# A change to a kernel

A Trainium2 kernel in raw Bass. Each change is traced through the code before it is run; then its result is given, and at the end why.

## The inputs

The reference program's inputs, by name, type and shape:

~~~text
x: float32 [2, 512, 1024]
ctx_4096: float32 [2, 1024, 1024]
g_xattn: float32 [2]
g_ffn: float32 [2]
L0_xattn_x1_scale: float32 [1]
L0_xattn_x1_zp: float32 [1]
L0_xattn_x2_scale: float32 [1]
L0_xattn_x2_zp: float32 [1]
L0_ffn_W_org: float32 [1024, 1024]
L0_ffn_lora_down: float32 [8, 1024, 64]
L0_ffn_lora_up: float32 [8, 64, 1024]
L0_ffn_lora_keys: float32 [8, 128]
L0_ffn_Wq: float32 [128, 1024]
L1_xattn_Wq: float32 [1024, 1024]
L1_xattn_Wk: float32 [1024, 256]
L1_xattn_Wv: float32 [1024, 256]
L1_xattn_Wo: float32 [1024, 1024]
L1_ffn_gate_w: float32 [1025, 3]
L1_ffn_gate_b: float32 [3]
L1_ffn_w1: float32 [3, 1024, 1024]
L1_ffn_b1: float32 [3, 1024]
L1_ffn_w2: float32 [3, 1024, 1024]
L1_ffn_b2: float32 [3, 1024]
~~~

## The kernel

This version passes the check below. Parts that the changes do not touch are left out, as marked.

~~~python
from contextlib import ExitStack
import numpy as np
import concourse.bass as bass
from concourse import mybir
F32 = mybir.dt.float32
BF16 = mybir.dt.bfloat16
I32 = mybir.dt.int32
ALU = mybir.AluOpType
ACT = mybir.ActivationFunctionType
AX = mybir.AxisListType
P = 128
B, S, D = 2, 512, 1024
SC = 1024
KT = D // P
TT = B * S // P
TB = S // P
HALF = 512
E_LORA, R_LORA, K_LORA = 8, 64, 128
ER = E_LORA * R_LORA
JT = ER // P
HEADS, KV_HEADS, HD = 32, 8, 32
REP = HEADS // KV_HEADS
KVD = KV_HEADS * HD
GROUPS = B * KV_HEADS
STEPS = REP * SC // P
EXPERTS, TOPK = 3, 2
SLOTS = B * TOPK
VISION = int(S * 0.3)
# ... lines 29 to 38 left out
CHUNKS = [("T", 0, k) for k in range(KT)] + [("T", 1, k) for k in range(4)]
for _k, _n in ((4, (0, 1)), (5, (2,)), (6, (3,)), (7, (4, 5))):
    CHUNKS += [("N", 0, n) for n in _n] + [("T", 1, _k)]
CHUNKS += [("N", *divmod(n, KT)) for n in range(6, B * KT)]
RING = 6
# ... lines 44 to 49 stand in the diff
Q_TURN = 14
Q_KEYS = 3
LEAD = 20
ROWS = REP * TB
TURN_AT = 16
ROW_LO_AT = 18
# ... lines 56 to 61 stand in the diff
    return range(count * (item - Q_S) // n, count * (item - Q_S + 1) // n) if item >= Q_S else range(0)
def scores_at(step):
    return range(step + STEPS + LEAD, min(step + STEPS + LEAD + 1, GROUPS * STEPS))
def s_bank(u):
    return (0, 1, 5 if u < STEPS + LEAD else 7)[u % 3]
def t_bank(g, t):
    return T_BANKS[(t + (g + 1 < GROUPS and t > TURN_AT)) % 3]
# ... lines 69 to 76 left out
def build(nc, x, ctx_nat, ctx_t, wts, lora_q, lora_keys, scalars, gate_w, w1, b1, w2, b2, out):
    with ExitStack() as ctx:
        def sb(name, shape, dt):
            return ctx.enter_context(nc.sbuf_tensor(name, shape, dt))
        def sem(name):
            return ctx.enter_context(nc.semaphore(name))
        X = sb("X", [P, TT * D], F32)
        XTh = sb("XTh", [P, KT * TT * P], BF16)
        XTl = sb("XTl", [P, KT * TT * P], BF16)
        R = [sb(f"R{i}", [P, KT * D], BF16) for i in range(6)]
        V = sb("V", [P, B * KT * KVD], F32)
# ... lines 88 to 99 left out
        tg = sb("tg", [P, 4], F32)
        qc = sb("qc", [P, 8], F32)
        stats = [sb(f"stats{i}", [P, 2, 6], F32) for i in range(2)]
# ... lines 103 to 108 stand in the diff
        lq = sb("lq", [P, B], F32)
        keys = sb("keys", [P, E_LORA], F32)
        coef = sb("coef", [1, 4, B * E_LORA], F32)
        coefs = sb("coefs", [1, B, 3], F32)
        cvec = sb("cvec", [P, B * JT], F32)
        mxp = [sb(f"mxp{i}", [P, REP, TB, 2], F32) for i in range(2)]
# ... lines 115 to 133 left out
        kv_h, kv_l = R[0][:, 0:half_r], R[0][:, half_r:]
        down_h, down_l = R[0][:, 0:half_r], R[0][:, half_r:]
        ct_h, ct_l = R[2], R[3]
# ... lines 137 to 142 left out
        CB = R[1][:, 0:half_r].bitcast(F32).rearrange("p (b n) -> p b n", b=B)
# ... lines 144 to 151 left out
        PB = [R[5 * (i // 2)][:, :].bitcast(F32)[:, (i % 2) * REP * S:(i % 2 + 1) * REP * S] for i in range(4)]
        QS = [R[1][:, i * REP * S:(i + 1) * REP * S] for i in range(3)]
        KS = [R[1][:, 3 * REP * S + i * SC:3 * REP * S + (i + 1) * SC] for i in range(2)] + [stage_c[1][:, 0:S].bitcast(BF16)]
        VS = [stage_c[1][:, S + i * KT * HD:S + (i + 1) * KT * HD] for i in range(2)]
        PS = [R[4][:, :].bitcast(F32)[:, i * REP * S:(i + 1) * REP * S] for i in range(2)] + [stage_pair[:, :]]
        o_raw = [stage_c[0][:, i * S:(i + 1) * S] for i in range(2)]
        p_sum = p_total[:, :]
        nat_h, nat_l = (xn[1][:, :].bitcast(BF16)[:, i * D:(i + 1) * D] for i in range(2))
        rec, onat = xn[1][:, 0:S], xn[1][:, S:]
        w1_h, w1_l, w2_h, w2_l = R[0], R[1], R[2], R[3]
        hid = R[5][:, :].bitcast(F32)
        b2b = xn[0]
        junk = V[:, 0:D // 2].bitcast(BF16)
        stage_e = stage_w + stage_c
# ... lines 166 to 171 stand in the diff
        w_in = [sem(f"w_in{i}") for i in range(RING_E)]
        c_in = [sem(f"c_in{i}") for i in range(RING)]
# ... lines 174 to 176 left out
        kv_first = sem("kv_first")
# ... lines 178 to 181 left out
        qc_step = sem("qc_step")
        tg_done = sem("tg_done")
        c_act = sem("c_act")
        c_clip = sem("c_clip")
        c_done = sem("c_done")
# ... lines 187 to 193 left out
        kv_step = sem("kv_step")
# ... lines 195 to 201 left out
        k_out = sem("k_out")
        cs_mm = sem("cs_mm")
        cb_done = sem("cb_done")
# ... lines 205 to 207 left out
        nat_mm = sem("nat_mm")
        x_up = sem("x_up")
# ... lines 210 to 245 left out
        ps_sum = [sem(f"ps_sum{i}") for i in range(2)]
        one_mm = sem("one_mm")
# ... lines 248 to 253 stand in the diff
        abs_done = sem("abs_done")
        lg_mm = sem("lg_mm")
# ... lines 256 to 275 left out
        def o_cols(g):
            b, kv = divmod(g, KV_HEADS)
            return slice(kv * D + b * S, kv * D + (b + 1) * S)
# ... lines 279 to 285 left out
        def _(sp):
# ... lines 287 to 291 left out
            def load_context(count):
                for _ in range(count):
                    n = loaded[0]
                    loaded[0] += 1
                    if n >= RING:
                        sp.wait_ge(c_done, n - RING + 1)
                    kind, b, k = CHUNKS[n]
                    sp.dma_start(ring[n % RING], (ctx_t if kind == "T" else ctx_nat)[b, k]).then_inc(c_in[n % RING], 16)
# ... lines 300 to 302 left out
            sp.dma_start(stage_w[0][:, 0:HALF], wts[0][:, 0:HALF]).then_inc(w_first, 16)
            load_context(1)
            sp.dma_start(stage_w[0][:, HALF:D], wts[0][:, HALF:D]).then_inc(w_in[0], 16)
# ... lines 306 to 322 left out
            def keys_out(b):
                sp.wait_ge(k_lo, 4 * (b + 1))
                for part, src in enumerate(kb[b]):
                    sp.dma_start(k_scr[b, part].rearrange("(c p) s -> p c s", c=2),
                                 src.rearrange("p (c s) -> p c s", c=2)).then_inc(k_out, 16)
            load_context(RING)
            keys_out(0)
            load_context(len(CHUNKS) - loaded[0])
# ... lines 331 to 334 left out
            sp.wait_ge(kv_step, KT * B)
# ... lines 336 to 339 left out
            sp.wait_ge(c_done, len(CHUNKS))
# ... lines 341 to 344 left out
            def queries_out(b, c):
                sp.wait_ge(q_lo, KT * b + c + 1)
                for part, src in enumerate((qb_h, qb_l)):
                    sp.dma_start(q_scr[c, bass.ds(b, 1), part].rearrange("o p s -> (o p) s"),
                                 src[:, (c % 4) * S:(c % 4 + 1) * S]).then_inc(q_out[c % 4], 16)
            def keys_in(g):
                b, kv = divmod(g, KV_HEADS)
                for row, part in ((0, 0), (32, 1), (64, 0)):
                    sp.dma_start(KS[g % 3][row:row + HD, :],
                                 k_scr[b, part, ds(kv, HD), :]).then_inc(qk_in[g % 3], 16)
            def queries_in(g):
                b, kv = divmod(g, KV_HEADS)
                for row, part in ((0, 0), (32, 0), (64, 1)):
                    sp.dma_start(QS[g % 3][row:row + HD, :].rearrange("p (h s) -> p h s", h=REP),
                                 q_scr[kv, b, part].rearrange("(h d) s -> d h s", h=REP)).then_inc(qk_in[g % 3], 16)
            def rows_in(g):
                sp.wait_ge(row_lo, g + 1)
# ... lines 362 to 367 stand in the diff
                keys_in(g)
            for item in range(B * KT):
# ... lines 370 to 377 left out
                    queries_in(item)
            for slot in range(4):
# ... lines 380 to 389 stand in the diff
                sp.reg_load(reg, idx[0:1, s:s + 1])
                return sp.snap(reg, min_val=0, max_val=EXPERTS - 1)
# ... lines 392 to 398 left out
            sp.wait_ge(o_lo, GROUPS)
            sp.wait_ge(st_mm, STEPS * GROUPS)
# ... lines 401 to 418 left out
            for s in range(SLOTS):
# ... lines 420 to 425 left out
                sp.dma_start(b2b[:, :], b2[bass.ds(e, 1), :].to_broadcast([P, D])).then_inc(b2_in, 16)
# ... lines 427 to 432 left out
        def _(pool):
# ... lines 434 to 439 left out
            def split(n, stage, hi, lo):
                pool.wait_ge(w_in[stage], 16 * ((n - stage) // 2 + 1) if isinstance(n, int) else 8 * n - 8 * stage + 16)
                pool.tensor_tensor(hi, stage_w[stage][:, :], zero[:, :].to_broadcast([P, D]), ALU.add).then_inc(wt_hi, 1)
# ... lines 443 to 450 left out
            for i in range(2):
                half = ds(i, HALF)
                pool.wait_ge((w_first, w_in[0])[i], 16)
                pool.tensor_tensor(kv_h[:, half], stage_w[0][:, half], zero[:, :].to_broadcast([P, HALF]),
                                   ALU.add).then_inc((kv_first, wt_hi)[i], 1)
                if i == 0:
                    pool.wait_ge(kv_first, 1)
                else:
                    pool.wait_ge(wt_hi, 1)
                pool.tensor_tensor(kv_l[:, half], stage_w[0][:, half], kv_h[:, half],
                                   ALU.subtract).then_inc((kv_first, wt_done)[i], 1)
# ... lines 462 to 467 stand in the diff
                    pool.wait_ge(x_row, t + 1)
                    xt = X[:, t * D:(t + 1) * D]
                    pool.tensor_tensor(xt, xt, CB[:, b, :], ALU.add).then_inc(x_pre, 1)
# ... lines 471 to 477 left out
            pool.tensor_tensor(lqw_h, LQW[:, :], zero[:, :].to_broadcast([P, KT * P]), ALU.add).then_inc(lqw_hi, 1)
# ... lines 479 to 482 left out
            pool.wait_ge(k_out, 64)
# ... lines 484 to 490 left out
            def stage_values(g):
# ... lines 492 to 494 left out
                src = V[:, b * KT * KVD:(b + 1) * KT * KVD].rearrange("p (t n) -> p t n", t=KT)
                pool.tensor_copy(VS[g % 2].rearrange("p (t n) -> p t n", t=KT), src[:, :, ds(kv, HD)]).then_inc(vs_done, 1)
            stage_values(0)
            stage_values(1)
            split_group("o", o_h, o_l)
# ... lines 500 to 506 stand in the diff
                pool.wait_ge(o_hi, g + 1)
                pool.tensor_tensor(XTl[:, cols], onat, XTh[:, cols], ALU.subtract).then_inc(o_lo, 1)
            for slot in range(4):
                pool.wait_ge(q_out[slot], 16 * 2 * B * KT // 4)
            for g in range(GROUPS):
                for j in range(KT // 2):
                    pool.wait_ge(exp_done, STEPS * g + 2 * REP * (j + 1))
                    if j == 3:
                        pool.wait_ge(ps_sum[0], 16 * (g + 1))
                    elif g > 0 and j == 1:
                        pool.wait_ge(ps_sum[1], 16 * g)
                    elif g > 0:
# ... lines 519 to 523 left out
                    if j == 0 and 1 <= g < GROUPS - 1:
# ... lines 525 to 529 left out
            for g in range(GROUPS - 2, GROUPS):
# ... lines 531 to 542 left out
        def _(pe):
            pe.wait_ge(madeb, 2)
            def triple(outs, ah, al, bh, bl, first, last):
                for a, bs in ((ah, bh), (ah, bl), (al, bh)):
                    for o, m in zip(outs, bs):
                        mm = pe.matmul(o, a, m, start=first and a is ah and bs is bh,
                                       stop=last and a is al)
                return mm
            def chunk_part(t, k, n0, n):
                return t[:, k * D + n0:k * D + n0 + n]
            def weight_part(t, k, n0, n):
                return t[:, k * HALF + n0:k * HALF + n0 + n]
            def keys_tile(b, k):
                for m in range(2):
# ... lines 557 to 573 stand in the diff
                    if b > 0 and k == 0 and t % 2 == 0:
                        pe.wait_ge((v_act, v_dve)[t // 4], t // 2 % 2 + 1)
                    for a, r in ((ct_h, kv_h), (ct_h, kv_l), (ct_l, kv_h)):
                        mm = pe.matmul(bank[4 + t // 2][:, (t % 2) * KVD:(t % 2 + 1) * KVD], chunk_part(a, k, t * P, P),
                                       weight_part(r, k, KVD, KVD), start=k == 0 and t % 2 == 0 and a is ct_h and r is kv_h,
                                       stop=False, skip_group_check=True)
                return mm
            def keys_values(b):
                for k in range(KT):
                    if b > 0 or k > 0:
# ... lines 584 to 590 stand in the diff
                        values_tile(b, k)
                        keys_tile(b, k).then_inc(kv_step, 1)
                    else:
                        keys_tile(b, k)
                        values_tile(b, k).then_inc(kv_step, 1)
# ... lines 596 to 599 left out
            def column_sums(b):
                for h in range(2):
                    for k in range(KT):
# ... lines 603 to 610 stand in the diff
                for k in range(KT):
                    mm = pe.transpose(bank[4 + k // 4][:, (k % 4) * P:(k % 4 + 1) * P], xn[par][:, k * P:(k + 1) * P],
                                      identf[:, :])
# ... lines 614 to 621 stand in the diff
                                       Q2[t // TB][:, k * D + h * HALF:k * D + (h + 1) * HALF],
                                       start=k == 0, stop=k == KT - 1)
                mm.then_inc(nat_mm, 1)
            def lora_query(b):
                pe.wait_ge(t_lo, 2 * TB * (b + 1))
                for k in range(KT):
                    r = slice(k * D + b * S, k * D + (b + 1) * S)
                    w = slice(k * P, (k + 1) * P)
                    mm = triple([bank[LQ_BANK[b]][:, :]], lqw_h[:, w], lqw_l[:, w], [XTh[:, r]], [XTl[:, r]],
                                k == 0, k == KT - 1)
                mm.then_inc(lq_mm, 1)
# ... lines 633 to 639 left out
            def lora_hidden(u):
                b, j = divmod(u, JT)
                for k in range(KT):
                    mm = triple([bank[H_BANK[u]][:, :]], down_h[:, k * ER + j * P:k * ER + (j + 1) * P],
                                down_l[:, k * ER + j * P:k * ER + (j + 1) * P],
                                [XTh[:, k * D + b * S:k * D + (b + 1) * S]], [XTl[:, k * D + b * S:k * D + (b + 1) * S]],
                                k == 0, k == KT - 1)
                mm.then_inc(h_mm, 1)
            pe.wait_ge(c_done, CHUNKS.index(("N", 0, KT - 1)) + 1)
            pe.wait_ge(v_dve, 4)
            pe.wait_ge(v_act, 4)
            column_sums(0)
            pe.wait_ge(k_lo, 8)
# ... lines 653 to 667 stand in the diff
            quantised_tile(TT - 1)
            turn_behind(TT - 3, 1)
            pe.wait_ge(const_in, 48)
# ... lines 671 to 673 left out
            pe.wait_ge(x_up, 2 * (TT - 1))
            lora_hidden(1)
            lora_spread(0)
            turn_behind(TT - 2, 0)
            pe.wait_ge(cv_done, 2)
            lora_hidden(2)
            turn_behind(TT - 1, 1)
            pe.wait_ge(h_lo, 1)
            lora_hidden(3)
            pe.wait_ge(x_up, 2 * TT)
# ... lines 684 to 693 left out
            def token_tile(m, t, par, w_h, w_l, lora):
                pe.wait_ge(x_up, 2 * (m - 1))
                outs = [bank[2 * par][:, :], bank[2 * par + 1][:, :]]
                for k in range(KT):
# ... lines 698 to 700 left out
                    mm = triple(outs, XTh[:, cols], XTl[:, cols],
                                [w_h[:, k * D + h * HALF:k * D + (h + 1) * HALF] for h in range(2)],
                                [w_l[:, k * D + h * HALF:k * D + (h + 1) * HALF] for h in range(2)],
                                k == 0, k == KT - 1 and not lora)
                if lora:
                    if isinstance(t, int) and t == 0:
                        pe.wait_ge(h_lo, B * JT)
                    for j in range(JT):
                        cols = bass.ds(j * D + t * P, P)
                        mm = triple(outs, HT_h[:, cols], HT_l[:, cols],
                                    [up_h[:, j * D + h * HALF:j * D + (h + 1) * HALF] for h in range(2)],
                                    [up_l[:, j * D + h * HALF:j * D + (h + 1) * HALF] for h in range(2)],
                                    False, j == JT - 1)
                mm.then_inc(nat_mm, 1)
# ... lines 715 to 718 left out
            def query_item(item, steps=()):
# ... lines 720 to 722 left out
                for k in range(KT):
# ... lines 724 to 729 left out
                    mm = triple([bank[Q_BANKS[item % 4]][:, :]], q_h[:, w], q_l[:, w], [XTh[:, r]], [XTl[:, r]],
                                k == 0, k == KT - 1)
                mm.then_inc(q_mm, 1)
# ... lines 733 to 742 left out
            pe.wait_ge(x_up, 4 * TT)
            def score_step(u):
# ... lines 745 to 748 left out
                pe.matmul(bank[s_bank(u)][:, :], QS[g % 3][0:96, h * S + qt * P:h * S + (qt + 1) * P],
                          KS[g % 3][0:96, kh * HALF:(kh + 1) * HALF], start=True, stop=True).then_inc(s_mm, 1)
# ... lines 751 to 755 left out
            def over_keys(out_bank, weights, probs, first, last):
                for h in range(REP):
                    mm = pe.matmul(out_bank[h * HD:(h + 1) * HD, :], weights, probs[:, h * S:(h + 1) * S],
# ... lines 759 to 775 left out
            def output_part(t, k, first, last):
# ... lines 777 to 780 left out
                for n in range(first, last):
                    h, i = n % 2, n // 2
                    mm = pe.matmul(outs[h], a[i][:, cols], b[i][:, k * D + h * HALF:k * D + (h + 1) * HALF],
                                   start=k == 0 and i == 0, stop=k == KT - 1 and i == 2)
                return mm
            def output_tile(t, gate_parts=range(0)):
                pe.wait_ge(x_up, 2 * (2 * TT + t - 1))
                for k in range(KT):
                    for n in range(6):
                        mm = output_part(t, k, n, n + 1)
# ... lines 791 to 794 left out
            def output_step(n):
# ... lines 796 to 800 left out
                mm = output_part(0, n // 6, n % 6, n % 6 + 1)
# ... lines 802 to 842 left out
            def gate_part(b, n):
# ... lines 844 to 850 left out
                mm = pe.matmul(bank[6][:, 2 * t * EXPERTS:2 * t * EXPERTS + count], (XTl if low else XTh)[:, cols],
# ... lines 852 to 871 left out
            def hidden_tile(s, b, f):
                pe.wait_ge(act_done, KT * s + (f - 3))
                for k in range(KT):
# ... lines 875 to 878 left out
                    mm = triple([bank[f % 4][:, :]], w1_h[:, w], w1_l[:, w], [XTh[:, cols]], [XTl[:, cols]],
# ... lines 880 to 884 left out
            def second_layer(s):
                for i in range(TB):
# ... lines 887 to 891 left out
                    for halves in ((0,), (1,)) if i == TB - 1 else ((0, 1),):
                        for f in range(KT):
# ... lines 894 to 897 left out
                            mm = triple([outs[h] for h in halves], HT_h[:, cols], HT_l[:, cols],
# ... lines 899 to 901 left out
                        mm.then_inc(b_half if halves == (0,) else b_mm, 1)
            def first_part(f, k):
                if k == 0 and f % 2 == 0:
                    pe.wait_ge(x_up, 6 * TT - 2 + f)
                w = slice(k * D + f * P, k * D + (f + 1) * P)
                mm = triple([bank[f][:, :]], w1_h[:, w], w1_l[:, w], [XTh[:, k * D:k * D + S]],
                            [XTl[:, k * D:k * D + S]], k == 0, k == KT - 1)
                if k == KT - 1:
                    mm.then_inc(a_mm, 1)
# ... lines 911 to 934 left out
        def _(act):
            act.dma_start(sc[:, :], scalars.to_broadcast([P, N_SC])).then_inc(sc_in, 16)
# ... lines 937 to 939 left out
            def chunk(n):
                kind, b, k = CHUNKS[n]
                act.wait_ge(c_in[n % RING], 16 * (n // RING + 1))
                if kind == "T":
                    if b == 1:
                        act.wait_ge(kv_step, k + 1)
                    act.activation(ct_h[:, k * D:(k + 1) * D], ring[n % RING], ACT.Copy).then_inc(c_act, 1)
                else:
                    act.activation(ring[n % RING], ring[n % RING], ACT.Identity, bias=sc[:, SC_Z2:SC_Z2 + 1],
                                   scale=rs2[:, 0:1]).then_inc(c_act, 1)
# ... lines 950 to 952 left out
            def scale_x(t):
                act.wait_ge(xn_done, t + 1)
                act.activation(xn[t % 2][:, :], xn[t % 2][:, :], ACT.Identity, bias=sc[:, SC_Z1:SC_Z1 + 1],
                               scale=rs1[:, 0:1]).then_inc(xq_sc, 1)
            def row_sum(t):
# ... lines 958 to 960 left out
                act.activation(junk_q, XQ[:, t * D:(t + 1) * D], ACT.Copy, accum_out=rowq[:, t:t + 1]).then_inc(rowq_done, 1)
            def values_out(b):
                act.wait_ge(kv_vals, b + 1)
                for i in range(2):
                    at_v = b * KT * KVD + i * HALF
                    act.activation(V[:, at_v:at_v + HALF], bank[4 + i][:, :], ACT.Copy).then_inc(v_act, 1)
            def keys_out(b):
# ... lines 968 to 973 stand in the diff
                               bias=rterm[:, t:t + 1]).then_inc(x_row, 1)
            def chunks(first, last):
                for n in range(first, last):
                    chunk(n)
# ... lines 978 to 984 left out
            act.wait_ge(qc_step, 2)
# ... lines 986 to 1019 left out
            chunks(26, 29)
            values_out(1)
# ... lines 1022 to 1027 stand in the diff
            def rows_upper(m, t):
                act.wait_ge(xn_done, TT + m + 1)
                if t > 0:
                    act.wait_ge(hi_t[t - 1], 16 * (m // TT))
                elif m == 2 * TT:
                    act.wait_ge(o_lo, GROUPS)
                act.activation(nat_h, xn[0][:, :], ACT.Copy).then_inc(nat_hi, 1)
# ... lines 1035 to 1043 left out
            def scale_rows(t):
# ... lines 1045 to 1048 left out
                act.activation(xn[t % 2][:, :], X[:, t * D:(t + 1) * D], ACT.Identity, bias=lnv[t % 2][:, 6:7],
                               scale=lnv[t % 2][:, 5:6]).then_inc(xn_done, 1)
            def turned_out(t):
                act.wait_ge(turned, t + 1)
                for i in range(2):
                    act.activation(xt_tile(XTh, t, i), bank[4 + i][:, :].rearrange("p (k n) -> p k n", k=4),
                                   ACT.Copy).then_inc(t_hi, 1)
            def lora_exp(b):
                act.wait_ge(co_step, 6 * b + 3)
                act.activation(coef[0:1, 1, ds(b, E_LORA)], coef[0:1, 2, ds(b, E_LORA)], ACT.Exp,
                               scale=float(K_LORA) ** -0.5 / S).then_inc(co_exp, 1)
            def hidden_out(u):
# ... lines 1061 to 1063 left out
                act.activation(HT_h[:, j * D + b * S:j * D + (b + 1) * S], bank[H_BANK[u]][:, :], ACT.Copy,
                               scale=cvec[:, u:u + 1]).then_inc(h_hi, 1)
            scale_rows(0)
            scale_rows(1)
            act.wait_ge(c_done, len(CHUNKS))
# ... lines 1069 to 1086 left out
            def row_out(g):
# ... lines 1088 to 1090 left out
                act.activation(row_h[:, :], bank[turn_bank(g)][0:ROWS, 0:P], ACT.Copy).then_inc(row_hi, 1)
            def outputs_out(g):
                act.wait_ge(pv_mm, KT * (g + 1))
                if g >= 2:
                    act.wait_ge(o_mul, g - 1)
                act.activation(o_raw[g % 2], bank[5][:, :], ACT.Copy).then_inc(o_out, 1)
            def divided_hi(g):
                act.wait_ge(o_mul, g + 1)
# ... lines 1099 to 1106 stand in the diff
                    kt, h = divmod(t, REP)
                    act.wait_ge(st_mm, STEPS * g + t + 1)
                    if h == 0 and KT * g + kt >= 4:
                        act.wait_ge(pv_mm, KT * g + kt - 3)
                        act.wait_ge(p_add, (KT * g + kt - 4) // 2 + 1)
                    act.activation(PB[kt % 4][:, h * S:(h + 1) * S], bank[t_bank(g, t)][:, :], ACT.Exp,
                                   scale=float(HD) ** -0.5).then_inc(exp_done, 1)
                    if g + 1 < GROUPS and t == TURN_AT:
# ... lines 1115 to 1122 left out
            for item in range(B * KT):
# ... lines 1124 to 1128 left out
                act.activation(qb_h[:, (item % 4) * S:(item % 4 + 1) * S], bank[Q_BANKS[item % 4]][:, :],
                               ACT.Copy).then_inc(q_hi, 1)
            for g in range(GROUPS):
                exp_group(g)
            outputs_out(GROUPS - 1)
            divided_hi(GROUPS - 2)
            root(3 * TT, 0)
            sums_out(GROUPS - 1)
            act.wait_ge(vs_done, GROUPS)
            def weights_hi(first, count):
                for c in range(first, first + count):
                    landed, n_landed = expert_in(N_WT + c)
                    act.wait_ge(landed, n_landed)
                    act.activation((w1_h, w2_h)[c // KT][:, ds(c % KT, D)], stage_e[c % RING_E][:, :],
                                   ACT.Copy).then_inc(ew_act, 1)
            divided_hi(GROUPS - 1)
# ... lines 1145 to 1153 left out
            act.wait_ge(pv_mm, KT * GROUPS)
            act.wait_ge(p_add, KT // 2 * GROUPS)
# ... lines 1156 to 1192 left out
        def _(dve):
# ... lines 1194 to 1196 left out
            def chunk(n):
                kind, b, k = CHUNKS[n]
# ... lines 1199 to 1244 left out
            def values_out(b):
                dve.wait_ge(kv_vals, b + 1)
                for i in range(2):
                    at_v = b * KT * KVD + (2 + i) * HALF
                    dve.tensor_copy(V[:, at_v:at_v + HALF], bank[6 + i][:, :]).then_inc(v_dve, 1)
            def keys_out(b):
                dve.wait_ge(kv_step, KT * (b + 1))
# ... lines 1252 to 1255 left out
            def constants():
                dve.wait_ge(sc_in, 16)
                dve.reciprocal(rs1[:, :], sc[:, SC_S1:SC_S1 + 1]).then_inc(qc_step, 1)
                dve.reciprocal(rs2[:, :], sc[:, SC_S2:SC_S2 + 1]).then_inc(qc_step, 1)
                dve.wait_ge(tg_done, 1)
                dve.tensor_tensor(qc[:, 0:1], sc[:, SC_S1:SC_S1 + 1], sc[:, SC_S2:SC_S2 + 1], ALU.mult).then_inc(qc_step, 1)
                dve.tensor_scalar(qc[:, 1:2], sc[:, SC_Z1:SC_Z1 + 1], -1.0, MID, ALU.mult, ALU.add).then_inc(qc_step, 1)
                dve.tensor_scalar(qc[:, 2:3], sc[:, SC_Z2:SC_Z2 + 1], -1.0, MID, ALU.mult, ALU.add).then_inc(qc_step, 1)
                dve.wait_ge(qc_step, 5)
                dve.tensor_scalar(qc[:, 6:7], qc[:, 0:1], tg[:, 0:1], None, ALU.mult).then_inc(qc_step, 1)
                dve.tensor_scalar(qc[:, 5:6], qc[:, 1:2], float(D), None, ALU.mult).then_inc(qc_step, 1)
                dve.wait_ge(qc_step, 7)
                dve.tensor_tensor(qc[:, 3:4], qc[:, 6:7], qc[:, 1:2], ALU.mult).then_inc(qc_step, 1)
                dve.tensor_tensor(qc[:, 4:5], qc[:, 6:7], qc[:, 2:3], ALU.mult).then_inc(qc_step, 1)
                dve.wait_ge(qc_step, 9)
            def gate_parts():
# ... lines 1272 to 1274 left out
                dve.tensor_copy(gw_h, full).then_inc(qc_step, 1)
                dve.wait_ge(qc_step, 10)
                dve.tensor_tensor(gw_l, full, gw_h, ALU.subtract).then_inc(qc_step, 1)
# ... lines 1278 to 1283 left out
            def chunks(first, last):
                for n in range(first, last):
                    chunk(n)
# ... lines 1287 to 1310 left out
            values_out(1)
            chunks(27, 28)
# ... lines 1313 to 1319 stand in the diff
                    dve.tensor_scalar(CB[:, b, h * HALF:(h + 1) * HALF], bank[4 + 2 * b + h][:, :], qc[:, 3:4], None,
                                      ALU.mult).then_inc(cb_done, 1)
# ... lines 1322 to 1326 left out
            def quantised_update(t):
                dve.wait_ge(x_pre, t + 1)
# ... lines 1329 to 1335 stand in the diff
                    dve.wait_ge(xn_done, TT + t - 1)
                statistics(TT + t, x_tile(t), t % 2, lambda: lo_parts(t - 2, t - 2) if t >= 2 else None)
# ... lines 1338 to 1343 left out
            def lora_shares(b):
# ... lines 1345 to 1354 left out
                dve.reciprocal(inverse, total).then_inc(co_step, 1)
# ... lines 1356 to 1362 left out
            def hidden_lo(u):
                b, j = divmod(u, JT)
                cols = slice(j * D + b * S, j * D + (b + 1) * S)
# ... lines 1366 to 1374 stand in the diff
                dve.wait_ge(xq_t[t], 16)
            quantised_update(2)
            column_terms(1)
# ... lines 1378 to 1393 left out
            def org_norm(t):
                m = TT + t
                dve.wait_ge(nat_mm, m + 1)
                for h in range(2):
                    xh = X[:, t * D + h * HALF:t * D + (h + 1) * HALF]
                    dve.scalar_tensor_tensor(out=xh, in0=bank[2 * (t % 2) + h][:, :], scalar=tg[:, 2:3], in1=xh,
                                             op0=ALU.mult, op1=ALU.add).then_inc(x_up, 1)
                dve.wait_ge(x_up, 2 * (m + 1))
# ... lines 1402 to 1418 left out
                org_norm(t)
            def invert(g, quarter):
# ... lines 1421 to 1429 stand in the diff
                dve.wait_ge(s_mm, u + 1)
                if n == 0 and m == 0 and head >= 2 * REP:
                    dve.wait_ge(mx_done, head // REP - 1)
                dve.tensor_reduce(mxp[head // REP % 2][:, m, n // 2, n % 2:n % 2 + 1], bank[s_bank(u)][:, :],
                                  AX.X, ALU.max).then_inc(s_max, 1)
                if u % STEPS == STEPS - 1:
                    g = u // STEPS
# ... lines 1437 to 1449 left out
            for item in range(B * KT):
# ... lines 1451 to 1454 left out
                cols = slice((item % 4) * S, (item % 4 + 1) * S)
                dve.wait_ge(q_hi, item + 1)
                dve.tensor_tensor(qb_l[:, cols], bank[Q_BANKS[item % 4]][:, :], qb_h[:, cols], ALU.subtract).then_inc(q_lo, 1)
            for g in range(GROUPS):
                for t in range(STEPS):
                    for u in scores_at(STEPS * g + t):
# ... lines 1461 to 1468 stand in the diff
                m = 2 * TT + t
                dve.wait_ge(nat_mm, m + 1)
                for h in range(2):
                    xh = X[:, t * D + h * HALF:t * D + (h + 1) * HALF]
                    dve.scalar_tensor_tensor(out=xh, in0=bank[2 * (t % 2) + h][:, :], scalar=tg[:, 1:2], in1=xh,
                                             op0=ALU.mult, op1=ALU.add).then_inc(x_up, 1)
                dve.wait_ge(x_up, 2 * (m + 1))
            def output_norm(t):
# ... lines 1477 to 1482 left out
                def free():
# ... lines 1484 to 1486 left out
                    else:
                        dve.wait_ge(st_mm, STEPS * GROUPS)
# ... lines 1489 to 1493 left out
            def last_reciprocals():
                for quarter in range(4):
                    invert(GROUPS - 1, quarter)
# ... lines 1497 to 1510 left out
            def choose_experts(b):
# ... lines 1512 to 1516 left out
                nxt(dve.reciprocal(rt[:, b, 1:2], rt[:, b, 0:1]))
                nxt(dve.tensor_scalar(rt[:, b, 2:3], AS[:, b, 1:2], 1.0 / ((S - VISION) * D), None, ALU.mult))
# ... lines 1519 to 1523 left out
                nxt(dve.tensor_tensor(L[:, tiles, :], logits[:, 0, :, :], rb[:, b:b + 1, :].to_broadcast([P, TB, EXPERTS]), ALU.add))
# ... lines 1525 to 1579 left out
            for s in range(SLOTS):
# ... lines 1581 to 1598 left out
                for i in range(TB):
# ... lines 1600 to 1608 left out
                    for h in range(2):
                        hc = slice(h * HALF, (h + 1) * HALF)
                        xh = X[:, t * D + h * HALF:t * D + (h + 1) * HALF]
                        dve.scalar_tensor_tensor(out=xh, in0=b2b[:, hc], scalar=TV[:, j * TT + t:j * TT + t + 1], in1=xh,
                                                 op0=ALU.mult, op1=ALU.add).then_inc(eo_done, 1)
                    for h in range(2):
                        xh = X[:, t * D + h * HALF:t * D + (h + 1) * HALF]
# ... lines 1616 to 1631 left out
    def chunks(w):
        n = D // w.shape[1]
        return w.reshape(-1, n, P, w.shape[1]).transpose(0, 2, 1, 3).reshape(-1, P, D)
# ... lines 1635 to 1663 left out
~~~

## The check

Each version is built for the chip and then run in the instruction-level simulator with its race detector on. The run must end, and the outputs must be finite and agree with the reference within bounds. A version can fail by a data race, a semaphore race, a deadlock, NaN or inf, wrong values, a read of memory that it has not written, or a refusal by the build. The simulator fills memory that was never written with NaN and refuses most reads of bytes that still belong to an earlier tile.

## Change 1, to the kernel above

~~~diff
--- before.py
+++ after.py
@@ -44,6 +44,8 @@
 WARM = 60
 H_BANK = (7, 0, 6, 7, 1, 6, 7, 2)
 LQ_BANK = (6, 0)
+X_BANK = (0, 2, 6, 0, 2, 0, 2, 0)
+X_FREE = (0, 0, 0, 1, 2, 4, 5, 6)
 Q_BANKS = (6, 7, 2, 3)
 Q_S = 4
 Q_EARLY = 2
@@ -56,6 +58,9 @@
 T_BANKS = (2, 3, 4)
 TOTAL_AT = (2, 18)
 SUM_OUT_AT = 20
+FEW_AT = 8
+FEW = REP * S // P
+FEW_GROUPS = GROUPS - 2
 O_HI_AT = 28
 def scores_in(item):
     n, count = B * KT - Q_S, STEPS + LEAD
@@ -103,6 +108,7 @@
         mv = [sb(f"mv{i}", [P, 2], F32) for i in range(2)]
         lnv = [sb(f"lnv{i}", [P, 7], F32) for i in range(2)]
         p_total = sb("p_total", [P, S], F32)
+        few = sb("few", [P, 2 * FEW], F32)
         carrier = sb("carrier", [P, 1], F32)
         rterm = sb("rterm", [P, TT], F32)
         rowq = sb("rowq", [P, TT], F32)
@@ -166,6 +172,7 @@
         bank = [ctx.enter_context(nc.psum_tensor(f"bank{i}", [P, HALF], F32)) for i in range(8)]
         bank_b = [b[:, :].bitcast(BF16) for b in bank]
         k_scr = nc.dram_tensor("k_scr", [B, 2, KVD, SC], BF16, kind="Internal").ap()
+        r_scr = nc.dram_tensor("r_scr", [REP, S], F32, kind="Internal").ap()
         q_scr = nc.dram_tensor("q_scr", [KT, B, 2, P, S], BF16, kind="Internal").ap()
         sc_in = sem("sc_in")
         const_in = sem("const_in")
@@ -248,6 +255,10 @@
         o_out = sem("o_out")
         sum_out = sem("sum_out")
         rec_done = sem("rec_done")
+        few_in = sem("few_in")
+        few_rec = sem("few_rec")
+        few_out = sem("few_out")
+        rec_in = sem("rec_in")
         o_mul = sem("o_mul")
         o_hi = sem("o_hi")
         o_lo = sem("o_lo")
@@ -362,6 +373,20 @@
                 for row, src in ((96, row_h), (97, row_l)):
                     sp.dma_start(QS[g % 3][row:row + 1, :].rearrange("o (r n) -> o r n", r=ROWS),
                                  src[:, :]).then_inc(row_in, 16)
+            def sums_in(g):
+                sp.wait_ge(sum_out, g + 1)
+                for h in range(REP):
+                    sp.dma_start(few[h * HD:(h + 1) * HD, 0:FEW],
+                                 p_sum[h * HD:h * HD + 1, :].rearrange("o (i n) -> o i n", n=FEW)).then_inc(few_in, 16)
+            def reciprocals_in(g):
+                sp.wait_ge(few_rec, g + 1)
+                if g > 0:
+                    sp.wait_ge(rec_in, 16 * REP * g)
+                    sp.wait_ge(o_mul, g)
+                sp.dma_start(r_scr.rearrange("h (i n) -> (h i) n", n=FEW), few[:, FEW:2 * FEW]).then_inc(few_out, 16)
+                sp.wait_ge(few_out, 16 * (g + 1))
+                for h in range(REP):
+                    sp.dma_start(rec[h * HD:(h + 1) * HD, :], r_scr[h:h + 1, :].to_broadcast([HD, S])).then_inc(rec_in, 16)
             sp.wait_ge(k_out, 16 * 2 * B)
             sp.wait_ge(nat_mm, 2 * TT)
             for g in range(Q_KEYS):
@@ -380,10 +405,14 @@
                 sp.wait_ge(q_out[slot], 16 * 2 * B * KT // 4)
             for g in range(1, GROUPS):
                 rows_in(g)
+                if g >= 2:
+                    sums_in(g - 2)
                 if g + 2 < GROUPS:
                     sp.wait_ge(st_mm, STEPS * g)
                     queries_in(g + 2)
                     keys_in(g + 2)
+                if g >= 2:
+                    reciprocals_in(g - 2)
             reg = sp.alloc_register("expert_sp")
             def expert(s):
                 sp.wait_ge(idx_done, s // TOPK + 1)
@@ -462,6 +491,7 @@
             for n in range(1, 4):
                 split(n, n % 2, kv_h[:, ds(n, D)], kv_l[:, ds(n, D)])
             pool.wait_ge(kv_step, B * KT)
+            pool.wait_ge(c_done, len(CHUNKS))
             def add_columns(b):
                 pool.wait_ge(cb_done, 2 * (b + 1))
                 for t in range(b * TB, (b + 1) * TB):
@@ -500,7 +530,10 @@
             def divide(g):
                 if g > 0:
                     pool.wait_ge(o_lo, g)
-                pool.wait_ge(rec_done, 4 * (g + 1))
+                if g < FEW_GROUPS:
+                    pool.wait_ge(rec_in, 16 * REP * (g + 1))
+                else:
+                    pool.wait_ge(rec_done, 4 * (g - FEW_GROUPS + 1))
                 pool.tensor_tensor(onat, o_raw[g % 2], rec, ALU.mult).then_inc(o_mul, 1)
             def divided_lo(g):
                 cols = o_cols(g)
@@ -557,17 +590,26 @@
                     if b > 0 and k == 0:
                         pe.wait_ge(k_lo, 2 * (m + 1))
                     for a, r in ((kv_h, ct_h), (kv_h, ct_l), (kv_l, ct_h)):
-                        if b == 0 and k == 0 and m == 0:
-                            if a is kv_l:
-                                pe.wait_ge(kv_first, 2)
-                            elif r is ct_l:
-                                pe.wait_ge(c_done, 1)
-                            else:
-                                pe.wait_ge(kv_first, 1)
-                                pe.wait_ge(c_act, 1)
                         for h in range(2):
                             mm = pe.matmul(bank[2 * m + h][:, :], weight_part(a, k, m * P, P), chunk_part(r, k, h * HALF, HALF),
                                            start=k == 0 and a is kv_h and r is ct_h, stop=False, skip_group_check=True)
+                return mm
+            def first_tile():
+                pe.wait_ge(kv_first, 1)
+                pe.wait_ge(c_act, 1)
+                for a, r in ((kv_h, ct_h), (kv_l, ct_h), (kv_h, ct_l)):
+                    if a is kv_l:
+                        pe.wait_ge(kv_first, 2)
+                    elif r is ct_l:
+                        pe.wait_ge(c_done, 1)
+                    for m in range(2):
+                        for h in range(2):
+                            pe.matmul(bank[2 * m + h][:, :], weight_part(a, 0, m * P, P), chunk_part(r, 0, h * HALF, HALF),
+                                      start=a is kv_h and r is ct_h, stop=False, skip_group_check=True)
+                    for t in range(KT):
+                        mm = pe.matmul(bank[4 + t // 2][:, (t % 2) * KVD:(t % 2 + 1) * KVD], chunk_part(r, 0, t * P, P),
+                                       weight_part(a, 0, KVD, KVD), start=t % 2 == 0 and a is kv_h and r is ct_h,
+                                       stop=False, skip_group_check=True)
                 return mm
             def values_tile(b, k):
                 for t in (0, 1, 4, 5, 2, 3, 6, 7):
@@ -584,7 +626,9 @@
                         if b == 0:
                             pe.wait_ge(wt_done, k // 2 + 1)
                         pe.wait_ge(c_done, CHUNKS.index(("T", b, k)) + 1)
-                    if k == KT - 1:
+                    if b == 0 and k == 0:
+                        first_tile().then_inc(kv_step, 1)
+                    elif k == KT - 1:
                         values_tile(b, k).then_inc(kv_vals, 1)
                         keys_tile(b, k).then_inc(kv_step, 1)
                     elif b > 0 and k == 0:
@@ -603,8 +647,8 @@
                         mm = pe.matmul(bank[4 + 2 * b + h][:, :], onesb[:, :],
                                        Q2[b][:, k * D + h * HALF:k * D + (h + 1) * HALF], start=k == 0, stop=k == KT - 1)
                 mm.then_inc(cs_mm, 1)
-            def pair(m):
-                return bank[2 * (m % 2)], bank[2 * (m % 2) + 1]
+            def pair(t):
+                return bank[X_BANK[t]], bank[X_BANK[t] + 1]
             def turn_behind(n, par):
                 pe.wait_ge(xn_done, TT + n + 1)
                 pe.wait_ge(t_lo, 2 * n)
@@ -614,8 +658,8 @@
                 mm.then_inc(turned, 1)
             def quantised_tile(t):
                 pe.wait_ge(xq_t[t], 16)
-                if t >= 2:
-                    pe.wait_ge(x_up, 2 * (t - 1))
+                if X_FREE[t]:
+                    pe.wait_ge(x_up, 2 * X_FREE[t])
                 for h in range(2):
                     for k in range(KT):
                         mm = pe.matmul(pair(t)[h][:, :], XQT[:, k * D + t * P:k * D + (t + 1) * P],
@@ -653,15 +697,19 @@
             for t in range(2):
                 quantised_tile(t)
             quantised_tile(2)
+            quantised_tile(3)
             pe.wait_ge(cb_done, 2)
             turn_behind(0, 0)
-            quantised_tile(3)
             pe.wait_ge(c_done, len(CHUNKS))
+            quantised_tile(4)
+            turn_behind(1, 1)
+            pe.wait_ge(x_up, 2 * 3)
             column_sums(1)
-            turn_behind(1, 1)
-            for t in range(4, TT - 1):
-                quantised_tile(t)
-                turn_behind(t - 2, t % 2)
+            quantised_tile(5)
+            turn_behind(2, 0)
+            quantised_tile(6)
+            turn_behind(3, 1)
+            turn_behind(4, 0)
             pe.wait_ge(cb_done, 4)
             pe.wait_ge(lqw_done, 1)
             lora_query(0)
@@ -968,6 +1016,13 @@
                 act.wait_ge(kv_step, KT * (b + 1))
                 for i in range(4):
                     act.activation(kb[b][0][:, i * HALF:(i + 1) * HALF], bank[i][:, :], ACT.Copy).then_inc(k_hi, 1)
+            def column_terms(b):
+                act.wait_ge(cs_mm, b + 1)
+                act.wait_ge(qc_step, 9)
+                act.wait_ge(k_out, 32)
+                for h in range(2):
+                    act.activation(CB[:, b, h * HALF:(h + 1) * HALF], bank[4 + 2 * b + h][:, :], ACT.Copy,
+                                   scale=qc[:, 3:4]).then_inc(cb_done, 1)
             def add_rows(t):
                 act.wait_ge(rterm_done, 1)
                 act.activation(X[:, t * D:(t + 1) * D], X[:, t * D:(t + 1) * D], ACT.Identity,
@@ -1022,6 +1077,7 @@
             chunks(29, 30)
             keys_out(1)
             chunks(30, 32)
+            column_terms(0)
             for t in range(TT):
                 add_rows(t)
             act.wait_ge(const_in, 48)
@@ -1099,8 +1155,10 @@
                 act.activation(XTh[:, o_cols(g)], onat, ACT.Copy).then_inc(o_hi, 1)
             def sums_out(g):
                 act.wait_ge(one_mm, 2 * (g + 1))
-                if g > 0:
-                    act.wait_ge(rec_done, 4 * g)
+                if g > FEW_GROUPS:
+                    act.wait_ge(rec_done, 4 * (g - FEW_GROUPS))
+                elif g > 0:
+                    act.wait_ge(few_in, 16 * REP * g)
                 act.activation(p_sum, bank[6][:, :], ACT.Copy).then_inc(sum_out, 1)
             def exp_group(g):
                 for t in range(STEPS):
@@ -1313,7 +1371,7 @@
             keys_out(1)
             dve.wait_ge(rowq_done, TT)
             dve.tensor_scalar(rterm[:, :], rowq[:, :], qc[:, 5:6], qc[:, 4:5], ALU.add, ALU.mult).then_inc(rterm_done, 1)
-            chunks(28, 30)
+            chunks(28, 32)
             def column_terms(b):
                 dve.wait_ge(cs_mm, b + 1)
                 for h in range(2):
@@ -1329,7 +1387,7 @@
                 dve.wait_ge(nat_mm, t + 1)
                 for h in range(2):
                     xh = X[:, t * D + h * HALF:t * D + (h + 1) * HALF]
-                    dve.scalar_tensor_tensor(out=xh, in0=bank[2 * (t % 2) + h][:, :], scalar=qc[:, 6:7], in1=xh,
+                    dve.scalar_tensor_tensor(out=xh, in0=bank[X_BANK[t] + h][:, :], scalar=qc[:, 6:7], in1=xh,
                                              op0=ALU.mult, op1=ALU.add).then_inc(x_up, 1)
                 dve.wait_ge(x_up, 2 * (t + 1))
                 if t >= 2:
@@ -1366,9 +1424,6 @@
                 dve.wait_ge(h_hi, u + 1)
                 dve.scalar_tensor_tensor(out=HT_l[:, cols], in0=bank[H_BANK[u]][:, :], scalar=cvec[:, u:u + 1],
                                          in1=HT_h[:, cols], op0=ALU.mult, op1=ALU.subtract).then_inc(h_lo, 1)
-            dve.wait_ge(k_out, 32)
-            column_terms(0)
-            chunks(30, 32)
             quantised_update(0)
             quantised_update(1)
             for t in range(TT):
@@ -1421,9 +1476,13 @@
                 cols = slice(quarter * S // 4, (quarter + 1) * S // 4)
                 if quarter == 0:
                     dve.wait_ge(sum_out, g + 1)
-                    if g > 0:
-                        dve.wait_ge(o_mul, g)
+                    dve.wait_ge(o_mul, g)
                 dve.reciprocal(rec[:, cols], p_sum[:, cols]).then_inc(rec_done, 1)
+            def invert_few(g):
+                dve.wait_ge(few_in, 16 * REP * (g + 1))
+                if g > 0:
+                    dve.wait_ge(few_out, 16 * g)
+                dve.reciprocal(few[:, FEW:2 * FEW], few[:, 0:FEW]).then_inc(few_rec, 1)
             def maximum(u):
                 head, n = divmod(u, 8)
                 m = head % REP
@@ -1461,8 +1520,8 @@
                         maximum(u)
                     if g + 1 < GROUPS and t == ROW_LO_AT:
                         row_lows(g + 1)
-                    if g > 1 and t < STEPS // 2 and t % 4 == 2:
-                        invert(g - 2, t // 4)
+                    if g > 1 and t == FEW_AT:
+                        invert_few(g - 2)
             for quarter in range(4):
                 invert(GROUPS - 2, quarter)
             def output_up(t):
~~~

### Trace

1. Hunks in order.
- Constants: X_BANK and X_FREE are added, plus FEW_AT=8, FEW=4*512//128=16 and FEW_GROUPS=14.
- Memory: SBUF `few` [128,32] F32 (128 bytes a partition), DRAM `r_scr` [4,512], and four semaphores.
- SP: `sums_in` and `reciprocals_in` join the group loop.
- Pool: a wait on c_done 32; `divide` waits rec_in for g<14, else a rebased rec_done.
- PE: `first_tile` replaces chunk (0,0); `pair` goes by X_BANK; tiles, turns and column sums are reordered.
- ACT: `column_terms(0)` is new; `sums_out` waits few_in.
- DVE: chunks 28..31 run together, column_terms(0) and its k_out wait go, updates read X_BANK, `invert_few` replaces most inverts.

2. `first_tile`. For k=0, `weight_part` reaches columns 0..511, exactly the half that pool writes under kv_first (1 for hi, 2 for lo). The waits are kv_first 1 and c_act 1, then kv_first 2 before kv_l, then c_done 1 before ct_l. In banks 4..7 the start falls on even t in the first term. Odd t of the same bank follows without start onto cleared bits and overwrites, as the Trainium skill describes for TRN2. Later terms accumulate. One kv_step increment remains for k=0, as the b=1 copy wait `kv_step, k + 1` needs.

3. Who orders cb_done, now raised by two engines? ACT gives 1..2. PE waits cb_done 2 before column_sums(1), whose cs_mm lets DVE give 3..4. DVE therefore cannot meet an early wait for 2, and the ACT k_out wait passes down the same chain to DVE's write of CB[:,1]. ACT column_terms(0) needs cs_mm 1, qc_step 9 and k_out 32, none of which depends on later ACT work. DVE chunks 30 and 31 need ACT `chunks(30, 32)`, which stands before column_terms(0).

4. Few path shapes. Source row h*32 is [1,32,16] and the destination [32,16]; `rows_in` already pairs [1,16,128] with [16,128]. Partition h*32+i holds sums i*16..i*16+15 of head h. The store `"h (i n) -> (h i) n"` puts partition h*32+i at row h, columns from 16i. The broadcast returns row h to partitions h*32..h*32+31. The order agrees, provided that the 32 rows of a head in p_sum are equal; the lines that write bank 6 are left out.

5. Few path hazards.
- p_sum: `sums_out(g)` waits few_in 64g, so earlier reads have landed. At g=14 this is 896, which sums_in(13) completes; at g=15 it is rec_done 4, from invert(14).
- few[:,0:16]: sums_in(g+1) follows reciprocals_in(g) on SP, which waited few_rec g+1.
- few[:,16:32]: invert_few(g) waits few_out 16g.
- r_scr: the store waits rec_in 64g, and the broadcasts wait few_out 16(g+1).
- rec: the broadcast waits o_mul g. invert(14) waits o_mul 14, and divide(13) has waited rec_in 896.

6. Can this loop lock? At SP g=2, rows_in(2) needs DVE group 1 at t=18, sums_in(0) needs sum_out 1, and reciprocals_in(0) needs DVE group 2 at t=8. At g=15, sums_in(13) and reciprocals_in(13) need the same points one group earlier and at t=8. ACT at group g needs p_add of that group's first pair only from kt=4, t=16, so t=8 can be reached even with pool held in a divide. The exact pool line of that divide is left out. No cycle shows.

7. Quantised tiles against their bank owners.
- Tile 2 takes 6,7 after v_act 4 and v_dve 4.
- Tile 3 takes 0,1 after x_up 2 (tile 0).
- Tile 4 takes 2,3 after x_up 4 (tile 1).
- Tile 5 takes 0,1 after x_up 8 (tile 3).
- Tile 6 takes 2,3 after x_up 10 (tile 4).
- Tile 7 takes 0,1 after x_up 12 (tile 5).
- column_sums(1) takes 6,7 after x_up 6 (tile 2).

Within the tiles every reuse is covered.

8. Progress of the new order. DVE update 2 raises x_up to 6 before its lo_parts(0), which needs turn 0. PE turn 1 waits t_lo 2 from there, then runs column_sums(1). DVE column_terms(1) follows, update 3 gives x_up 8, and tile 5 goes. Turn 2 comes before tile 6, and turns 3 and 4 supply updates 5 and 6. This advances.

9. Who takes banks 0..3 after the tiles? H_BANK is unchanged: `(7, 0, 6, 7, 1, 6, 7, 2)`, so lora_hidden(1) writes bank 0. Its gate is `pe.wait_ge(x_up, 2 * (TT - 1))`, which is 14: tiles 0..6 drained. Before the change tile 6 lay in banks 0,1 and tile 7 in 2,3, so 14 freed bank 0. Now X_BANK[7] is 0: tile 7 lies in banks 0,1, and its drain is x_up 15 and 16.

PE order is quantised_tile(7), turn_behind(5,1), const_in 48, three unprinted lines, x_up 14, lora_hidden(1). Does another wait cover it? turn_behind(5) asks xn_done 14 and t_lo 10, which update 6 supplies through lo_parts(4); update 7 is not needed. The wait `x_up, 2 * TT` comes only after lora_hidden(3), and cv_done 2 only before lora_hidden(2). Lines 671 to 673 are left out, so a stronger wait there cannot be excluded, though a 16 there would make the following 14 pointless.

10. Consequence of step 9. DVE quantised_update(7) reads `bank[X_BANK[t] + h]`, bank 0 for h=0, while PE may start a new group in bank 0. Nothing printed orders the read before the write. The Trainium skill's PSUM page says that TensorE writing and VectorE reading one bank and quadrant at once collide, and the start would overwrite tile 7's product. With lucky timing DVE may finish first, but the order is still missing.

11. Remaining hidden banks: u=0 uses 7, long free of tile 2. Bank 1 (u=4) and bank 2 (u=7) come after the x_up 16 wait. lora_query(0) in bank 6 follows cb_done 4.

12. Weighing. The first-tile and reciprocal paths hold on the printed lines. The moved tile 7 left lora_hidden(1) with a stale threshold on bank 0. The forecast is a data race on PSUM bank 0 between PE and DVE; wrong values would be its possible result, met after the detector speaks.

Verdict before the run: it fails with a data race (chance of passing: 17 in 100).

### Result

The version failed with a data race.

~~~text
PsumBankConflict: PSUM bank conflict (core 0): PE WRITE(bank0) and the earlier DVE READ(bank0) both use PSUM bank 0, partitions 0-31, and nothing orders them: the earlier instruction is DVE instruction #281 and engine PE is only synchronized with DVE instructions through #280.
Prior Instruction I-11588 : DVE TensorScalarPtr wait:S[nat_mm]>=8 out=[dt.float32@X_set+7168:[[8192, 128], [1, 512]]] in=[dt.float32@bank0_set:[[512, 128], [1, 512]], dt.float32@qc_set+6:[[8, 128], [1, 1]], dt.float32@X_set+7168:[[8192, 128], [1, 512]]] op0=AluOpType.mult reverse0=False op1=AluOpType.add reverse1=False apply_transpose=False is_tensor_scalar_addr=False is_scalar_tensor_tensor=True is_tensor_tensor_scan=False negate_second_output=False  update:S[x_up]++1
Current Instruction I-2667 :  PE Matmult wait:S[x_up]>=14 out=[dt.float32@bank0_set:[[512, 128], [1, 512]]] in=[dt.bfloat16@XTh_set:[[8192, 128], [1, 512]], dt.bfloat16@R0_set+128:[[8192, 128], [1, 128]]] start_tensor_calc=True stop_tensor_calc=False tile_size=(128, 128) tile_position=(0, 0) 
~~~

## Trying a fix

Step 9 found it. DVE #281 is the h=0 read of update 7 (nat_mm>=8, X offset 7168 = 7 * 1024); I-2667 is lora_hidden(1), start on bank 0 behind x_up>=14. With X_BANK[7] = 0, the drain of tile 7, x_up 16, has to come first.

~~~diff
--- before.py
+++ after.py
@@ -720,5 +720,5 @@
             pe.wait_ge(wt_done, WT_AT["up"])
             lora_hidden(0)
-            pe.wait_ge(x_up, 2 * (TT - 1))
+            pe.wait_ge(x_up, 2 * TT)
             lora_hidden(1)
             lora_spread(0)
~~~

The wait for 16 orders both reads of tile 7 before lora_hidden(1) and whatever bank lora_spread(0) takes. A deadlock is unlikely: PE is already ordered behind DVE #280, so update 7 is next there and needs only nat_mm 8 and x_pre 8. The later wait for 16 becomes redundant. The main risk is a second fault that this one hid, in unprinted bank uses or in the later reciprocal path. Chance of passing: 80 in 100.

The patched version passed the check.

The passing run confirms that nothing else in this check fails. The patch cures the fault, since update 7 must now drain before `lora_hidden(1)`; it was not run on a chip. It gives up the overlap of `lora_hidden(1)` with that drain. A threshold of 15 would already cover bank 0; 16 also waits for the read of bank 1. The bank that `lora_spread(0)` takes is not printed, so whether it needs the 16 cannot be read here.

## Why change 1 failed

The deciding rule is on the PSUM page of the Trainium skill: a TensorE write and a VectorE read in one bank and quadrant must be ordered. Before the change `pair` used `bank[2 * (m % 2)]`, which put tile 6 in banks 0 and 1 and tile 7 in 2 and 3, so the old threshold did free bank 0.

On a chip, an overlap of the two would raise `PSUM_COLLISION` and give wrong reads, and an early start would overwrite the product of tile 7 (not run).

The trace in hindsight. The forecast was right. Steps 9 and 10 decided it, and they hold.

Step 9 left open a stronger wait in the unprinted lines 671 to 673. The message closes that: PE was synchronized only one DVE instruction short of the read.

Steps 4 and 6 rested partly on left-out lines (the bank 6 sums and the pool divide). The patched version keeps those paths unchanged, so the simulator pass shows no failure there; it proves nothing about a chip.

To carry over. When a change moves PSUM tiles to other banks, list for each bank its last drain and its next writer, including later phases whose code is untouched, and recompute whether each unchanged count wait still covers the tile that now lies there.
